# A change to a kernel

A Trainium2 kernel in Tile for eight cores. Each change is traced through the code before it is run; then its result is given, and at the end why.

## The inputs

From the reference program:

~~~python
kernel_name = 'mk_flamingo_gated_d2_seqx_r2_693188'
~~~

The reference program's inputs, by name, type and shape, before any split over the cores:

~~~text
x: bfloat16 [2, 2048, 512]
ctx_768: bfloat16 [2, 128, 384]
g_xattn: bfloat16 [2]
g_ffn: bfloat16 [2]
L0_xattn_Wq: bfloat16 [512, 512]
L0_xattn_bq: bfloat16 [512]
L0_xattn_Wkv: bfloat16 [1024, 384]
L0_xattn_bkv: bfloat16 [1024]
L0_xattn_Wo: bfloat16 [512, 512]
L0_xattn_bo: bfloat16 [512]
L0_ffn_w_router: bfloat16 [512]
L0_ffn_W_qkv: bfloat16 [1536, 512]
L0_ffn_W_out: bfloat16 [512, 512]
L0_ffn_g1: bfloat16 [512]
L0_ffn_g2: bfloat16 [512]
L0_ffn_W1: bfloat16 [1365, 512]
L0_ffn_W2: bfloat16 [1365, 512]
L0_ffn_W3: bfloat16 [512, 1365]
L1_xattn_Wq: bfloat16 [512, 1024]
L1_xattn_Wk: bfloat16 [384, 1024]
L1_xattn_Wv: bfloat16 [384, 1024]
L1_xattn_Wo: bfloat16 [1024, 512]
L1_xattn_bo: bfloat16 [512]
L1_ffn_w1: bfloat16 [2048, 512]
L1_ffn_conv_w: bfloat16 [2048, 1, 3]
L1_ffn_conv_b: bfloat16 [2048]
L1_ffn_w2: bfloat16 [512, 2048]
~~~

## The kernel

This version passes the check below. Parts that the changes do not touch are left out, as marked.

~~~python
import numpy as np
import ml_dtypes
import concourse.bass as bass
from concourse import mybir
from concourse.masks import make_identity
F32, BF, I16 = mybir.dt.float32, mybir.dt.bfloat16, mybir.dt.int16
ALU = mybir.AluOpType
ACT = mybir.ActivationFunctionType
AX = mybir.AxisListType
GROUP = [list(range(8))]
TINY = 1.2e-38
NEG = -1.0e30
ALL8 = ("core_a", "core_b", "hbm")
def input_shard_spec():
    return {
        "x": ("core_a", ("core_b", "hbm"), None),
        "ctx_768": ("core_a", None, None),
        "L0_ffn_W_qkv": (ALL8, None),
        "L0_ffn_W_out": (ALL8, None),
        "L1_ffn_w1": (ALL8, None),
        "L1_ffn_w2": (None, ALL8),
    }
def _core_table():
    t = np.zeros((8, 128, 72), np.float32)
    for c in range(8):
        b, r = divmod(c, 4)
        t[c, :, 0] = b == 0
        t[c, :, 1] = b == 1
        for rr in range(4):
            for k in range(4):
                t[c, :, 2 + rr * 4 + k] = TINY if rr < r else 0.0
                t[c, :, 18 + rr * 4 + k] = rr != r
                t[c, :, 34 + rr * 4 + k] = NEG if rr == r else 0.0
        if r > 0:
            t[c, :, 50 + c - 1] = 1.0
        if r < 3:
            t[c, :, 58 + c + 1] = 1.0
        for a in range(2):
            f = a * 91 + np.arange(91)
            t[c, :91, 66 + a] = (f < 169) | (c == 7)
    return t.reshape(8 * 128, 72)
def _causal_table():
    t = np.zeros((8, 128, 256), np.float32)
    for c in range(8):
        q = 64 * (c % 4) + np.arange(128) % 64
        t[c] = np.where(np.arange(256)[None, :] <= q[:, None], 0.0, NEG)
    return t.reshape(8 * 128, 256).astype(ml_dtypes.bfloat16)
def _const_table():
    ind0 = np.zeros((128, 4, 128), np.float32)
    ind1 = np.zeros((128, 8, 128), np.float32)
    for j in range(4):
        for e in range(4):
            ind0[32 * j + e, e] = -1.0
    for j in range(2):
        for e in range(8):
            ind1[64 * j + e, e] = -1.0
    return np.concatenate([ind0.reshape(128, -1), ind1.reshape(128, -1)], 1).astype(ml_dtypes.bfloat16)
def kernel(tc, ins, outs):
    nc = tc.nc
    ins = {k: v[:] for k, v in ins.items()}
    V, S, G, PE = nc.vector, nc.scalar, nc.gpsimd, nc.tensor
    out = outs[0]
    pid = nc.partition_id()
    b4 = (pid // 4) * 4
    import contextlib
    es = contextlib.ExitStack()
    if True:
# ... lines 68 to 73 left out
        def pb(shape, dt=F32):
            return psB.tile(shape, dt, name="pb", tag="B")
        def pvv(shape, dt=F32):
            return psV.tile(shape, dt, name="pv", tag="V")
        def pt_(shape, dt=F32):
            return psT.tile(shape, dt, name="pt", tag="T")
        turn = [0]
        def pm_(shape, dt=F32):
            turn[0] = (turn[0] + 1) % 6
            return (pb, pvv, pb, pvv, pb, pt_)[turn[0]](shape, dt)
        def pc(shape, dt=F32):
            return psC.tile(shape, dt, name="pc", tag="C")
        flip = [0]
        def evac(o, i):
            flip[0] ^= 1
            if flip[0]:
                V.tensor_copy(o, i)
            else:
                S.copy(o, i)
    cst_d = nc.inline_tensor(_const_table(), name="cst_tab")
    tab_d = nc.inline_tensor(_core_table(), name="core_tab")
    cau_d = nc.inline_tensor(_causal_table(), name="causal_tab")
    def body(fast):
        x_sb = wk.tile([128, 4, 512], BF, name="x_sb", tag="xs")
        nc.sync.dma_start(out=x_sb[:], in_=ins["x"][0].rearrange("(t p) d -> p t d", p=128))
        ctx_sb = cp.tile([128, 384], BF, name="ctx_sb")
        nc.scalar.dma_start(out=ctx_sb[:], in_=ins["ctx_768"][0])
        l0n = wk.tile([128, 7168], BF, name="l0n", tag="A")
        wq0n = l0n[:, 0:2048].rearrange("p (t d) -> p t d", t=4)
        wo0n = l0n[:, 2048:4096].rearrange("p (t d) -> p t d", t=4)
        wkvn = l0n[:, 4096:7168].rearrange("p (t d) -> p t d", t=8)
        nc.sync.dma_start(out=wq0n, in_=ins["L0_xattn_Wq"].rearrange("(t p) d -> p t d", p=128))
        nc.scalar.dma_start(out=wkvn, in_=ins["L0_xattn_Wkv"].rearrange("(t p) d -> p t d", p=128))
        nc.sync.dma_start(out=wo0n, in_=ins["L0_xattn_Wo"].rearrange("(t p) d -> p t d", p=128))
        cst = cp.tile([128, 1536], BF, name="cst")
        nc.sync.dma_start(out=cst[:], in_=cst_d[:, :])
        ind0 = cst[:, 0:512].rearrange("p (e c) -> p e c", e=4)
        ind1 = cst[:, 512:1536].rearrange("p (e c) -> p e c", e=8)
        tab = cp.tile([128, 72], F32, name="tab")
        nc.sync.dma_start(out=tab[:], in_=tab_d[bass.ds(pid * 128, 128), :])
        cau = cp.tile([128, 256], BF, name="cau")
        nc.sync.dma_start(out=cau[:], in_=cau_d[bass.ds(pid * 128, 128), :])
        vec = cp.tile([32, 128], BF, name="vec")
        nc.scalar.dma_start(out=vec[0:4, :], in_=ins["L0_xattn_bq"].rearrange("(t p) -> t p", p=128))
# ... lines 118 to 122 left out
        bv_row = wk.tile([1, 512], BF, name="bv_row", tag="hs")
        nc.scalar.dma_start(out=bv_row[:].rearrange("o (t j d) -> o t j d", t=4, j=4), in_=bkv_v[1].unsqueeze(0))
        bo0 = wk.tile([1, 512], BF, name="bo0", tag="rr")
        nc.scalar.dma_start(out=bo0[:], in_=ins["L0_xattn_bo"].unsqueeze(0))
        bo1 = cp.tile([1, 512], BF, name="bo1")
        nc.scalar.dma_start(out=bo1[:], in_=ins["L1_xattn_bo"].unsqueeze(0))
        cwn = cp.tile([16, 384], BF, name="cwn")
        nc.scalar.dma_start(out=cwn[:], in_=ins["L1_ffn_conv_w"].rearrange("(t p) o k -> t (p o k)", p=128))
        gsb = cp.tile([128, 4], BF, name="gsb")
        nc.scalar.dma_start(out=gsb[:, 0:2], in_=ins["g_xattn"].unsqueeze(0).broadcast_to([128, 2]))
        nc.scalar.dma_start(out=gsb[:, 2:4], in_=ins["g_ffn"].unsqueeze(0).broadcast_to([128, 2]))
        wr_bc = cp.tile([128, 512], BF, name="wr_bc")
        nc.scalar.dma_start(out=wr_bc[:], in_=ins["L0_ffn_w_router"].unsqueeze(0).broadcast_to([128, 512]))
        w12n = wk.tile([128, 2, 1024], BF, name="w12n", tag="x1b")
        w1n = w12n[:, 0, :].rearrange("p (a d) -> p a d", a=2)
        w2n = w12n[:, 1, :].rearrange("p (a d) -> p a d", a=4)
        nc.sync.dma_start(out=w1n, in_=ins["L1_ffn_w1"].rearrange("(t p) d -> p t d", p=128))
        nc.sync.dma_start(out=w2n, in_=ins["L1_ffn_w2"].rearrange("(t p) c -> p t c", p=128))
        n2 = wk.tile([128, 2304], BF, name="n2", tag="att", bufs=2)
        qkvn = n2[0:96, 0:1024].rearrange("p (a d) -> p a d", a=2)
        outn = n2[0:64, 1024:1536]
        f3n = n2[:, 1536:1536 + 728].rearrange("p (t f) -> p t f", t=4)
        n1 = wk.tile([128, 2048], BF, name="n1", tag="att", bufs=2)
        f1n = n1[0:91, 0:1024].rearrange("p (a d) -> p a d", a=2)
        f2n = n1[0:91, 1024:2048].rearrange("p (a d) -> p a d", a=2)
        nc.sync.dma_start(out=qkvn, in_=ins["L0_ffn_W_qkv"].rearrange("(t p) d -> p t d", p=96))
        nc.sync.dma_start(out=outn, in_=ins["L0_ffn_W_out"][:, :])
        f0 = pid * 169
        nc.sync.dma_start(out=f1n, in_=ins["L0_ffn_W1"][bass.ds(f0, 182), :].rearrange("(a p) d -> p a d", p=91))
        nc.sync.dma_start(out=f2n, in_=ins["L0_ffn_W2"][bass.ds(f0, 182), :].rearrange("(a p) d -> p a d", p=91))
        nc.sync.dma_start(out=f3n, in_=ins["L0_ffn_W3"][:, bass.ds(f0, 182)].rearrange("(t p) f -> p t f", p=128))
        wk1 = wk.tile([128, 3, 1024], BF, name="wk1", tag="kvA")
        nc.sync.dma_start(out=wk1[:], in_=ins["L1_xattn_Wk"].rearrange("(t p) e -> p t e", p=128))
        wv1 = wk.tile([128, 3, 1024], BF, name="wv1", tag="kvB")
        nc.sync.dma_start(out=wv1[:], in_=ins["L1_xattn_Wv"].rearrange("(t p) e -> p t e", p=128))
        wqo1 = wk.tile([128, 8192], BF, name="wqo1", tag="E")
        wq1 = wqo1[:, 0:4096].rearrange("p (t e) -> p t e", t=4)
        wo1 = wqo1[:, 4096:8192].rearrange("p (t e) -> p t e", t=8)
        nc.sync.dma_start(out=wq1, in_=ins["L1_xattn_Wq"].rearrange("(t p) e -> p t e", p=128))
        nc.sync.dma_start(out=wo1, in_=ins["L1_xattn_Wo"].rearrange("(t p) e -> p t e", p=128))
        idb = cp.tile([128, 128], BF, name="idb")
        make_identity(nc, idb[:])
        idf = cp.tile([128, 128], F32, name="idf")
        make_identity(nc, idf[:])
        ones = cp.tile([128, 128], BF, name="ones")
        V.memset(ones[:], 1.0)
        onesf = cp.tile([128, 128], F32, name="onesf")
        V.memset(onesf[:], 1.0)
        tri = cp.tile([128, 128], F32, name="tri")
        G.memset(tri[:], 0.0)
        G.affine_select(out=tri[:], in_=tri[:], compare_op=ALU.is_ge, fill=TINY, base=0,
                        pattern=[[-1, 128]], channel_multiplier=1)
        iot = cp.tile([128, 256], BF, name="iot")
        G.iota(iot[:], pattern=[[1, 256]], base=0, channel_multiplier=0, allow_small_or_imprecise_dtypes=True)
        mxp = cp.tile([128, 4, 128], BF, name="mxp")
        V.memset(mxp[:], 0.0)
        mxp1 = mxp
        mhalf = cp.tile([128, 4], F32, name="mhalf")
        V.memset(mhalf[:], -0.5)
        def rsq(out_ap, in_ap):
            G.tensor_tensor(out_ap, in_ap, mhalf[0:in_ap.shape[0], 0:in_ap.shape[1]], ALU.pow)
        def rstd_of(var_ap, shape, eps, name):
            w = wk.tile([shape[0], 2, shape[1]], F32, name=name + "r")
            G.tensor_scalar(w[:, 0, :], var_ap, eps, None, ALU.add)
            rsq(w[:, 1, :], w[:, 0, :])
            return w[:, 1, :]
        def stats(xt, P, n, name):
            st = wk.tile([P, n, 6], F32, name=name + "st")
            mv = wk.tile([P, n, 2], F32, name=name + "mv")
            for t in range(n):
                V.bn_stats(st[:, t, :], xt[:, t, :])
                V.bn_aggr(mv[:, t, :], st[:, t, :])
            return mv
        def to_T(src, n, name):
            dst = wk.tile([128, 4, n * 128], BF, name=name, tag="uT")
            for t in range(n):
                p = pm_([128, 4, 128], BF)
                for d in range(4):
                    PE.transpose(p[:, d, :], src[:, t, d * 128:(d + 1) * 128], idb[:])
                evac(dst[:, :, t * 128:(t + 1) * 128], p[:])
            return dst
        l0t = wk.tile([128, 7168], BF, name="l0t", tag="C")
        def wT(src, nrow, ncol, dst):
            for r in range(0, nrow, 2):
                nn = min(2, nrow - r)
                p = pm_([128, ncol, nn * 128], BF)
                for i in range(nn):
                    for c in range(ncol):
                        PE.transpose(p[:, c, i * 128:(i + 1) * 128], src[:, r + i, c * 128:(c + 1) * 128], idb[:])
                evac(dst[:, :, r * 128:(r + nn) * 128], p[:])
            return dst
        mv0 = stats(x_sb, 128, 4, "ln0")
        r0 = rstd_of(mv0[:, :, 1], [128, 4], 1e-5, "ln0e")
        u0 = wk.tile([128, 4, 512], BF, name="u0", tag="ub")
        for t in range(4):
            V.tensor_scalar(u0[:, t, :], x_sb[:, t, :], mv0[:, t, 0:1], r0[:, t:t + 1], ALU.subtract, ALU.mult)
        cT_ps = pm_([128, 3, 128], BF)
        for c in range(3):
            PE.transpose(cT_ps[:, c, :], ctx_sb[:, c * 128:(c + 1) * 128], idb[:])
        cT = cp.tile([128, 3, 128], BF, name="cT")
# ... lines 223 to 225 left out
        for r in range(0, 8, 2):
            p = pm_([128, 3, 256], BF)
            for i in range(2):
                for c in range(3):
# ... lines 230 to 235 left out
        tg = cp.tile([128, 4], F32, name="tg")
        S.activation(tg[:], gsb[:], ACT.Tanh)
        tx0, tx1, tf0, tf1 = (tg[:, i:i + 1] for i in range(4))
        vt_ps = pm_([128, 32], BF)
        PE.transpose(vt_ps[:, :], vec[:], idb[0:32, 0:32])
        vt = cp.tile([128, 32], F32, name="vt")
        V.tensor_copy(vt[:], vt_ps[:, :])
        bqT, g1T, g2T, cbT, bkT = vt[:, 0:4], vt[:, 4:8], vt[:, 8:12], vt[:, 12:28], vt[:, 28:32]
        cwT_ps = pm_([128, 3, 16], BF)
        for k in range(3):
            PE.transpose(cwT_ps[:, k, :], cwn[:].rearrange("t (p k) -> t k p", k=3)[:, k, :], idb[0:16, 0:16])
        cwT = cp.tile([128, 3, 16], F32, name="cwT")
        V.tensor_copy(cwT[:], cwT_ps[:])
        sc0 = float(1.0 / np.sqrt(32.0))
        kT0 = wk.tile([128, 4, 128], BF, name="kT0", tag="kT0")
        for e in range(4):
            p = pm_([128, 128])
            for c in range(3):
                PE.matmul(p[:, :], lhsT=kvv[:, c, 0, e * 128:(e + 1) * 128], rhs=cT[:, c, :], start=c == 0, stop=c == 2)
            V.tensor_scalar(kT0[:, e, :], p[:, :], bkT[:, e:e + 1], None, ALU.add)
        v0 = wk.tile([128, 16, 33], BF, name="v0", tag="v0")
        V.memset(v0[:, :, 32:33], 1.0)
        p = pm_([128, 512])
        for c in range(3):
            PE.matmul(p[:, :], lhsT=cT[:, c, :], rhs=kvv[:, c, 1, :],
# ... lines 261 to 263 left out
        qT0 = [wk.tile([128, 512], BF, name="qT0", tag="qo", bufs=8) for _ in range(4)]
        for e in range(4):
            p = pm_([128, 512])
            for d in range(4):
                PE.matmul(p[:, :], lhsT=wq0T[:, d, e * 128:(e + 1) * 128], rhs=u0T[:, d, :], start=d == 0, stop=d == 3)
            V.tensor_scalar(qT0[e][:], p[:, :], bqT[:, e:e + 1], sc0, ALU.add, ALU.mult)
        def exchange(o, i, how, pat, stream=None):
            with tc.collective(replica_groups=GROUP, shared_outs=[o], sems=1, stream=stream) as cc:
                inc = cc.remote_dma_broadcast_einops(o, i, remote_sem=cc.sems[0], **{how: pat})
                cc.wait_inc(cc.sems[0], inc, acquire=[o])
        wqo = wk.tile([128, 8192], BF, name="wqo", tag="B")
        wqkvT = wqo[:, 0:6144].rearrange("p (t c) -> p t c", t=4)
        woutT = wqo[:, 6144:8192].rearrange("p (t c) -> p t c", t=4)
        fw2T = wk.tile([128, 4, 1456], BF, name="fw2T", tag="D")
        fw3T = wk.tile([91, 16, 512], BF, name="fw3T", tag="A")
        fw1T = wk.tile([128, 4, 1456], BF, name="fw1T", tag="C")
        shr = wk.tile([128, 768 + 256 + 728 * 2 + 1024], BF, name="shr", tag="m4b")
        s_qkv = shr[:, 0:768].rearrange("p (t c) -> p t c", t=4)
        p = pm_([128, 4, 192], BF)
        for d in range(4):
            for a in range(2):
                PE.transpose(p[:, d, a * 96:(a + 1) * 96], qkvn[:, a, d * 128:(d + 1) * 128], idb[0:96, 0:96])
        evac(s_qkv, p[:])
        s_out = shr[:, 768:1024].rearrange("p (t c) -> p t c", t=4)
        p = pm_([128, 4, 64], BF)
        for d in range(4):
            PE.transpose(p[:, d, :], outn[:, d * 128:(d + 1) * 128], idb[0:64, 0:64])
        evac(s_out, p[:])
        s_f = []
        for off, src in ((1024, f1n), (1752, f2n)):
            s = shr[:, off:off + 728].rearrange("p (t c) -> p t c", t=4)
            p = pm_([128, 4, 2, 92], BF)
            for d in range(4):
                for a in range(2):
                    PE.transpose(p[:, d, a, 0:91], src[:, a, d * 128:(d + 1) * 128], idb[0:91, 0:91])
            evac(s.rearrange("p t (a c) -> p t a c", a=2), p[:, :, :, 0:91])
            s_f.append(s)
        s_f3 = shr[0:91, 2480:3504].rearrange("p (t c) -> p t c", t=2)
        p = pm_([91, 2, 512], BF)
        for a in range(2):
            for d in range(4):
# ... lines 305 to 312 left out
        def send_weights(grp):
            with tc.collective(replica_groups=GROUP, shared_outs=[g[0] for g in grp], sems=len(grp), stream="w" if fast else None) as cc:
                incs = [cc.remote_dma_broadcast_einops(o, i, remote_sem=cc.sems[k], repeat=pat) for k, (o, i, pat) in enumerate(grp)]
                for k, g in enumerate(grp):
                    cc.wait_inc(cc.sems[k], incs[k], acquire=[g[0]])
        send_weights(groups[0])
        if fast:
            send_weights(groups[1])
        wsum = wk.tile([128, 2], F32, name="wsum")
        V.tensor_reduce(wsum[:, 0:1], w1n, AX.XY, ALU.add, apply_absolute_value=True)
        V.tensor_reduce(wsum[:, 1:2], w2n, AX.XY, ALU.add, apply_absolute_value=True)
        wsa = wk.tile([128, 8, 2], F32, name="wsa")
        exchange(wsa[:], wsum[:], "repeat", "R p f -> S p R f", stream="q" if fast else None)
        ws2 = wk.tile([128, 2], F32, name="ws2")
        V.reduce_sum(ws2[:], wsa[:].rearrange("p r f -> p f r"), AX.X)
        p = pm_([128, 2])
        PE.matmul(p[:, :], lhsT=onesf[:], rhs=ws2[:], start=True, stop=True)
        sw = cp.tile([128, 2], F32, name="sw")
        V.tensor_scalar(sw[:], p[:, :], 1.0 / (2048 * 512), 1e-5, ALU.mult, ALU.max)
        hsw = wk.tile([128, 2, 2], F32, name="hsw")
        V.tensor_scalar(hsw[:, 0, :], sw[:], 0.5, None, ALU.mult)
        V.tensor_scalar(hsw[:, 1, :], sw[:], -0.5, None, ALU.mult)
        wqs = [wk.tile([128, 1024], BF, name="wqb0", tag="f512", bufs=3), wk.tile([128, 1024], BF, name="wqb1", tag="sbc")]
        for k in range(2):
            a = wk.tile([128, 1024], BF, name="wqa", tag="f512", bufs=3)
            V.tensor_scalar(a[:], w12n[:, k, :], hsw[:, 1, k:k + 1], None, ALU.is_lt)
            V.scalar_tensor_tensor(wqs[k][:], w12n[:, k, :], hsw[:, 0, k:k + 1], a[:], ALU.is_gt, ALU.subtract)
        s_w1 = wk.tile([128, 4, 256], BF, name="s_w1")
        p = pm_([128, 4, 256], BF)
        for d in range(4):
            for a in range(2):
                PE.transpose(p[:, d, a * 128:(a + 1) * 128], wqs[0][:, a * 512 + d * 128:a * 512 + (d + 1) * 128], idb[:])
        evac(s_w1[:], p[:])
        s_w2 = wk.tile([128, 2, 512], BF, name="s_w2")
        p = pm_([128, 2, 512], BF)
        for c in range(2):
            for d in range(4):
                PE.transpose(p[:, c, d * 128:(d + 1) * 128], wqs[1][:, d * 256 + c * 128:d * 256 + (c + 1) * 128], idb[:])
        evac(s_w2[:], p[:])
        rcs = cp.tile([128, 2, 64], F32, name="rcs")
        def attention(qT, kT, v, dh, ind, mxt, name):
            oT = []
            nj, ne = 128 // dh, 16 * dh // 128
            if not fast:
                maxT = wk.tile([128, 512], BF, name=name + "maxT", tag="maxT")
                pm = pt_([128, 512], BF)
                for t in range(4):
# ... lines 360 to 367 left out
                    yield oT
                S.copy(maxT[:], pm[:, :])
            gc = 4 * dh // 128
            def scores(g):
                att = wk.tile([128, 4, 512], BF, name=name + "att", tag="att", bufs=2)
                for i in range(4):
                    p = pb([128, 512])
                    e, j = divmod(g * 4 + i, nj)
                    js = slice(j * dh, (j + 1) * dh)
                    PE.matmul(p[:, :], lhsT=kT[js, e, :], rhs=qT[e][js, :], start=True, stop=fast)
                    if not fast:
                        PE.matmul(p[:, :], lhsT=ind[js, e, :], rhs=maxT[js, :], start=False, stop=True)
                    S.activation(att[:, i, :], p[:, :], ACT.Exp)
                return att
            def values(g, att):
                ons = []
                for t in range(4):
                    po = pvv([128, 4, dh + 1])
                    for i in range(4):
                        PE.matmul(po[:, i, :], lhsT=att[:, i, t * 128:(t + 1) * 128], rhs=v[:, g * 4 + i, :], start=True, stop=True)
                    rc = rcs[:, dh // 64, g * 16 + t * 4:g * 16 + t * 4 + 4].unsqueeze(2)
                    V.reciprocal(rc, po[:, :, dh:dh + 1])
                    on = wk.tile([128, 4, dh], BF, name=name + "on", tag="on", bufs=6)
                    V.tensor_tensor(on[:], po[:, :, 0:dh], rc.to_broadcast([128, 4, dh]), ALU.mult)
                    ons.append(on[:].rearrange("p h d -> p (h d)"))
                return ons
            def turned(ons):
                pt = pt_([128, gc, 512], BF)
                for t in range(4):
                    for c in range(gc):
                        PE.transpose(pt[:, c, t * 128:(t + 1) * 128], ons[t][:, c * 128:(c + 1) * 128], idb[:])
                o = wk.tile([128, gc, 512], BF, name=name + "oT", tag="oT", bufs=4)
                evac(o[:], pt[:])
                oT.extend(o[:, c, :] for c in range(gc))
# ... lines 402 to 424 left out
        x1 = cp.tile([128, 4, 512], F32, name="x1")
# ... lines 426 to 431 left out
        x1b = wk.tile([128, 4, 512], BF, name="x1b", tag="x1b")
        S.copy(x1b[:], x1[:])
        sc1 = 0.125
        kT1 = cp.tile([128, 8, 128], BF, name="kT1")
# ... lines 436 to 442 left out
        v1 = cp.tile([128, 16, 65], BF, name="v1")
# ... lines 444 to 451 left out
        nwsum = wk.tile([128, 1], F32, name="nwsum")
# ... lines 453 to 456 left out
        sown = cp.tile([128, 4], F32, name="sown")
        x2 = x1
        for t in range(4):
            jk = wk.tile([128, 512], F32, name="jk", tag="f512", bufs=3)
# ... lines 461 to 463 left out
        sall = cp.tile([128, 8, 4], F32, name="sall")
        exchange(sall[:], sown[:], "repeat", "R p f -> S p R f")
        l2 = wk.tile([128, 6, 4], F32, name="l2")
# ... lines 467 to 476 left out
        u2 = wk.tile([128, 4, 512], BF, name="u2", tag="ub")
        qT1 = [wk.tile([128, 512], BF, name="qT1", tag="qo", bufs=8) for _ in range(8)]
        sel = wk.tile([128, 4], F32, name="sel")
        def dense():
# ... lines 481 to 494 left out
            cf = wk.tile([128, 4], F32, name="cf")
            V.tensor_scalar(cf[:], sel[:], -1.0, 1.0, ALU.mult, ALU.add)
            V.tensor_scalar(cf[:], cf[:], tx1, None, ALU.mult)
            for t in range(4):
# ... lines 499 to 501 left out
                PE.matmul(p[:, :], lhsT=ones[0:1, :], rhs=bo1[:], start=False, stop=True)
                V.scalar_tensor_tensor(x2[:, t, :], p[:, :], cf[:, t:t + 1], x2[:, t, :], ALU.mult, ALU.add)
                yield
        dn = dense()
        def fill(n):
            for _ in range(n):
                next(dn, None)
        ms = contextlib.ExitStack()
        ms.enter_context(tc.manual_schedule(engines={mybir.EngineType.PE}))
        sj = wk.tile([128, 16], F32, name="sj")
        V.tensor_copy(sj[:].rearrange("p (r t) -> p r t", r=4), sall[:, bass.ds(b4, 4), :])
        V.tensor_tensor(sj[:], sj[:], tab[:, 18:34], ALU.mult)
        V.tensor_tensor(sj[:], sj[:], tab[:, 34:50], ALU.add)
        sb_ps = pc([128, 512])
        for t in range(4):
            PE.transpose(sb_ps[:, t * 128:(t + 1) * 128], sown[:, t:t + 1].to_broadcast([128, 128]), idf[:])
        s_bc = wk.tile([128, 512], F32, name="s_bc", tag="sbc")
        V.tensor_copy(s_bc[:], sb_ps[:, :])
        rk = pc([128, 4])
        zr = wk.tile([1, 4], BF, name="zr")
        V.memset(zr[:], 0.0)
        PE.matmul(rk[:, :], lhsT=ones[0:1, :], rhs=zr[:], start=True, stop=False)
        def count(M):
            for i in range(4):
                PE.matmul(rk[:, i:i + 1], lhsT=M[:, i * 128:(i + 1) * 128], rhs=ones[:, 0:1], start=False, stop=False)
        for t in range(4):
            M = wk.tile([128, 512], BF, name="M", tag="M", bufs=3)
# ... lines 529 to 532 left out
            if t < 3:
                V.tensor_scalar(M[:, (t + 1) * 128:], s_bc[:, (t + 1) * 128:], sown[:, t:t + 1], TINY, ALU.subtract, ALU.is_lt)
            count(M)
        fill(2)
        for k in range(16):
            if k % 3 == 2:
                fill(1)
            M = wk.tile([128, 512], BF, name="M", tag="M", bufs=3)
            V.tensor_scalar(M[:], s_bc[:], sj[:, k:k + 1], tab[:, 2 + k:3 + k], ALU.subtract, ALU.is_lt)
            count(M)
        PE.matmul(rk[:, :], lhsT=ones[0:1, :], rhs=zr[:], start=False, stop=True)
        P = wk.tile([128, 4, 256], BF, name="P", tag="P")
# ... lines 545 to 547 left out
        snd = wk.tile([128, 8, 4, 64], BF, name="snd", tag="kvB")
# ... lines 549 to 557 left out
        rcv = wk.tile([128, 8, 4, 64], BF, name="rcv", tag="m4b")
        exchange(rcv[:].rearrange("p r d s -> p r (d s)"), snd[:].rearrange("p r d s -> p r (d s)"), "rearrange", "R p S f -> S p R f")
        fill(2)
        PT = cp.tile([64, 4, 512], BF, name="PT")
        for g in range(0, 4, 2):
            Pp = pc([64, 2, 512], BF)
            for t in range(4):
                for i in range(2):
                    PE.transpose(Pp[:, i, t * 128:(t + 1) * 128], P[:, t, (g + i) * 64:(g + i + 1) * 64], idb[:])
            S.copy(PT[:, g:g + 2, :], Pp[:])
        fill(1)
        px = pc([64, 512])
# ... lines 570 to 572 left out
        x1s = wk.tile([64, 1, 512], F32, name="x1s")
        V.tensor_copy(x1s[:, 0, :], px[:, :])
        mvs = stats(x1s, 64, 1, "lns")
        rs2w = wk.tile([64, 4], F32, name="rs2w")
        G.tensor_scalar(rs2w[:, 0:1], mvs[:, 0, 1:2], 1.0 + 1e-6, 1e-11, ALU.mult, ALU.add)
        G.tensor_scalar(rs2w[:, 1:2], mvs[:, 0, 1:2], 1e-5, None, ALU.add)
        rsq(rs2w[:, 2:4], rs2w[:, 0:2])
        fill(2)
        hs1 = wk.tile([64, 512], BF, name="hs1", tag="hs")
        V.tensor_scalar(hs1[:], x1s[:, 0, :], mvs[:, 0, 0:1], rs2w[:, 2:3], ALU.subtract, ALU.mult)
        us = wk.tile([64, 512], F32, name="us")
        V.tensor_scalar(us[:], x1s[:, 0, :], mvs[:, 0, 0:1], rs2w[:, 3:4], ALU.subtract, ALU.mult)
        def ms_of(src, name):
            st = wk.tile([64, 6], F32, name=name + "st")
            mv = wk.tile([64, 2], F32, name=name + "mv")
            V.bn_stats(st[:], src)
            V.bn_aggr(mv[:], st[:])
            m2 = wk.tile([64, 1], F32, name=name + "m2")
            V.scalar_tensor_tensor(m2[:], mv[:, 0:1], mv[:, 0:1], mv[:, 1:2], ALU.mult, ALU.add)
            return rstd_of(m2[:], [64, 1], 1e-6, name + "e")
        def small_T(src, name, gT=None):
            p = pc([128, 4, 64], BF)
            for d in range(4):
                PE.transpose(p[:, d, :], src[:, d * 128:(d + 1) * 128], idb[0:64, 0:64])
            dst = wk.tile([128, 4, 64], BF, name=name)
            if gT is None:
                V.tensor_copy(dst[:], p[:])
            else:
                V.tensor_tensor(dst[:], p[:], gT.unsqueeze(2).to_broadcast([128, 4, 64]), ALU.mult)
            return dst
        hT = small_T(hs1, "hT", g1T)
        hall = wk.tile([128, 8, 256], BF, name="hall", tag="kvB")
        exchange(hall[:], hT[:].rearrange("p d s -> p (d s)"), "repeat", "R p f -> S p R f")
        hb = wk.tile([128, 4, 4, 64], BF, name="hb", tag="hb")
        V.tensor_copy(hb[:].rearrange("p d r s -> p r d s"), hall[:, bass.ds(b4, 4), :].rearrange("p r (d s) -> p r d s", d=4))
        hbv = hb[:].rearrange("p d r s -> p d (r s)")
        qTm = wk.tile([128, 4, 64], BF, name="qTm")
# ... lines 610 to 615 left out
        kvm = wk.tile([128, 2, 1024], BF, name="kvm", tag="xs")
# ... lines 617 to 630 left out
        mm = wk.tile([128, 8], F32, name="mm")
        pm = wk.tile([128, 8, 256], BF, name="pm", tag="kvB")
        ssum = wk.tile([128, 8], F32, name="ssum")
        for j in range(4):
            p = pc([128, 2, 256])
            PE.matmul(p[:, :, :], lhsT=idb[:], rhs=cau[:].unsqueeze(1).to_broadcast([128, 2, 256]), start=True, stop=False)
            for e in range(4):
                hh, pr = e % 2, e // 2
                js = slice(j * 32, (j + 1) * 32)
                PE.matmul(p[64 * hh:64 * hh + 64, pr, :], lhsT=qTm[js, e, :], rhs=kTm[js, e, :], start=False, stop=e >= 2)
            V.reduce_max(mm[:, j * 2:j * 2 + 2], p[:], AX.X, negate=True)
            for i in range(2):
                ii = j * 2 + i
                S.activation(pm[:, ii, :], p[:, i, :], ACT.Exp, bias=mm[:, ii:ii + 1], accum_out=ssum[:, ii:ii + 1])
        fill(3)
        rsum = wk.tile([128, 8], F32, name="rsum")
        V.reciprocal(rsum[:], ssum[:])
        pmT = wk.tile([128, 2, 8, 128], BF, name="pmT", tag="m4b")
# ... lines 649 to 653 left out
        def pv_out(pT, nk, v, dh, rsm, woT, ne, name, bias=None):
# ... lines 655 to 664 left out
            on = wk.tile([128, npr, nj, dh], BF, name=name + "on")
            V.tensor_tensor(on[:], po[:], rsm[:].rearrange("p (j r) -> p r j", j=nj).unsqueeze(3).to_broadcast([128, npr, nj, dh]), ALU.mult)
            pt = pc([128, npr, 128], BF)
            for pr in range(npr):
                PE.transpose(pt[:, pr, :], on[:, pr].rearrange("p j d -> p (j d)"), idb[:])
            oT = wk.tile([128, ne, 64], BF, name=name + "oT_s", tag="v0")
            V.tensor_copy(oT[:], pt[:].rearrange("p r (h q) -> p (r h) q", h=2))
            y = pc([64, 512])
            for e in range(ne):
                PE.matmul(y[:, :], lhsT=oT[:, e, :], rhs=woT[:, e, :], start=e == 0, stop=(e == ne - 1 and bias is None))
            if bias is not None:
                PE.matmul(y[:, :], lhsT=ones[0:1, 0:64], rhs=bias[:], start=False, stop=True)
            return y
        xa = pv_out(pmT, 2, lambda k, h: vm[:, k, h * 32:(h + 1) * 32], 32, rsum, woutT, 4, "m")
        rr = wk.tile([64, 512], F32, name="rr", tag="rr")
        V.tensor_tensor(rr[:], xa[:, :], us[:], ALU.add)
        rr2 = ms_of(rr[:], "rm2")
        fill(2)
        hs2 = wk.tile([64, 512], BF, name="hs2", tag="hs")
        V.tensor_scalar(hs2[:], rr[:], rr2, None, ALU.mult)
        h2T = small_T(hs2, "h2T", g2T)
        gT = wk.tile([91, 16, 64], BF, name="gT", tag="sbc")
        for hf in range(2):
# ... lines 688 to 695 left out
            th = wk.tile([91, 8, 64], F32, name="th", tag="f512", bufs=3)
            S.activation(th[:], p1[:], ACT.Tanh, scale=0.5)
            sl = wk.tile([91, 8, 64], F32, name="sl", tag="f512", bufs=3)
            V.scalar_tensor_tensor(sl[:], th[:], 1.0, p1[:], ALU.add, ALU.mult)
            V.scalar_tensor_tensor(gT[:, hf * 8:hf * 8 + 8, :], sl[:], 0.5, p2[:], ALU.mult, ALU.mult)
        xf = pc([64, 512])
        for f in range(16):
            PE.matmul(xf[:, :], lhsT=gT[:, f, :], rhs=fw3T[:, f, :], start=f == 0, stop=f == 15)
        V.tensor_tensor(rr[:], xf[:, :], rr[:], ALU.add)
        fill(1)
        x2s = x1s
        V.scalar_tensor_tensor(x2s[:, 0, :], rr[:], tg[0:64, 2:3], x1s[:, 0, :], ALU.mult, ALU.add)
        dl = us
        V.tensor_tensor(dl[:], rr[:], us[:], ALU.subtract)
        V.tensor_scalar(dl[:], dl[:], tg[0:64, 2:3], None, ALU.mult)
        w1qT = wk.tile([128, 4, 2048], BF, name="w1qT", tag="B")
        w2qT = wk.tile([128, 16, 512], BF, name="w2qT", tag="C")
        with tc.collective(replica_groups=GROUP, shared_outs=[w1qT[:], w2qT[:]], sems=2, stream="q" if fast else None) as cc:
            i1 = cc.remote_dma_broadcast_einops(w1qT[:], s_w1[:], remote_sem=cc.sems[0], repeat="R p t c -> S p t (R c)")
            i2 = cc.remote_dma_broadcast_einops(w2qT[:], s_w2[:], remote_sem=cc.sems[1], repeat="R p k d -> S p (R k) d")
            cc.wait_inc(cc.sems[0], i1, acquire=[w1qT[:]])
            cc.wait_inc(cc.sems[1], i2, acquire=[w2qT[:]])
        mvs2 = stats(x2s, 64, 1, "lns2")
        rs2 = rstd_of(mvs2[:, :, 1], [64, 1], 1e-5, "lns2e")
        u2s = wk.tile([64, 512], BF, name="u2s", tag="hs")
# ... lines 721 to 727 left out
        qTs = wk.tile([128, 8, 64], BF, name="qTs", tag="kT0")
        V.tensor_scalar(qTs[:], p[:], sc1, None, ALU.mult)
        fill(1)
        mms = wk.tile([128, 8], F32, name="mms")
        sms = wk.tile([128, 8, 128], F32, name="sms", tag="m4b")
        pms = wk.tile([128, 8, 128], BF, name="pms", tag="hb")
        for j in range(2):
# ... lines 735 to 740 left out
            V.reduce_max(mms[:, jr], p[:], AX.X)
            V.tensor_tensor(sms[:, jr, :], p[:], mms[:, jr].unsqueeze(2).to_broadcast([128, 4, 128]), ALU.subtract)
            S.activation(pms[:, jr, :], sms[:, jr, :], ACT.Exp)
        p = pc([128, 8, 128], BF)
        for i in range(8):
            PE.transpose(p[:, i, :], pms[:, i, :], idb[:])
        pmsT = wk.tile([128, 1, 8, 128], BF, name="pmsT", tag="P")
        evac(pmsT[:, 0], p[:])
        son = wk.tile([128, 4, 2, 64], BF, name="son")
        rss = wk.tile([128, 2, 4, 1], F32, name="rss")
        for j in range(2):
# ... lines 752 to 756 left out
            V.reciprocal(rss[:, j], po[:, :, 64:65])
            V.tensor_tensor(son[:, :, j, :], po[:, :, 0:64], rss[:, j].to_broadcast([128, 4, 64]), ALU.mult)
        pt = pc([128, 4, 128], BF)
        for pr in range(4):
            PE.transpose(pt[:, pr, :], son[:, pr].rearrange("p j d -> p (j d)"), idb[:])
        soT = wk.tile([128, 8, 64], BF, name="soT", tag="v0")
# ... lines 763 to 767 left out
        dlb = wk.tile([64, 512], BF, name="dlb", tag="hs")
        V.scalar_tensor_tensor(dlb[:], ys[:, :], tg[0:64, 1:2], dl[:], ALU.mult, ALU.add)
        fill(100)
        dall = wk.tile([64, 8, 512], BF, name="dall", tag="kvA")
        exchange(dall[:], dlb[:], "repeat", "R p f -> S p R f")
        db = wk.tile([64, 4, 512], BF, name="db", tag="x1b")
        V.tensor_copy(db[:], dall[:, bass.ds(b4, 4), :])
        mv3 = wk.tile([128, 4, 2], F32, name="mv3")
        xq = wk.tile([128, 4, 512], BF, name="xq", tag="ub")
        x3 = x2
        xqT = wk.tile([128, 4, 512], BF, name="xqT", tag="uT")
        hsb = wk.tile([128, 16, 514], BF, name="hsb", tag="A")
        r3 = wk.tile([128, 3, 4], F32, name="r3")
        for t in range(4):
            p = pm_([128, 512])
            for g in range(4):
                PE.matmul(p[:, :], lhsT=PT[:, g, t * 128:(t + 1) * 128], rhs=db[:, g, :], start=g == 0, stop=g == 3)
            V.tensor_tensor(x3[:, t, :], p[:, :], x2[:, t, :], ALU.add)
        def ln_quant(ts):
            for t in ts:
                st = wk.tile([128, 6], F32, name="st3", tag="st3", bufs=2)
                V.bn_stats(st[:], x3[:, t, :])
                V.bn_aggr(mv3[:, t, :], st[:])
            t0, t1 = ts[0], ts[-1] + 1
            G.tensor_scalar(r3[:, 0, t0:t1], mv3[:, t0:t1, 1], 1e-5, None, ALU.add)
            rsq(r3[:, 1, t0:t1], r3[:, 0, t0:t1])
            V.scalar_tensor_tensor(r3[:, 2, t0:t1], mv3[:, t0:t1, 0], -1.0, r3[:, 1, t0:t1], ALU.mult, ALU.mult)
            am = wk.tile([128, 2, 2], F32, name="am", tag="am", bufs=2)
            xcs = []
            for t in ts:
                xc = wk.tile([128, 512], F32, name="xc", tag="f512", bufs=3)
                xcs.append(xc)
                S.activation(xc[:], x3[:, t, :], ACT.Identity, scale=r3[:, 1, t:t + 1], bias=r3[:, 2, t:t + 1])
                V.tensor_reduce(am[:, 0, t - t0:t - t0 + 1], xc[:], AX.X, ALU.max, apply_absolute_value=True)
            V.tensor_scalar(am[:, 1, :], am[:, 0, :], 1e-5, 1.0 / 127.0, ALU.max, ALU.mult)
            V.reciprocal(am[:, 0, :], am[:, 1, :])
            for t, xc in zip(ts, xcs):
                i = t - t0
                xi = wk.tile([128, 512], I16, name="xi", tag="M", bufs=3)
# ... lines 807 to 812 left out
        def ffn_in(h, c):
            hc = slice(h * 256, h * 256 + 256)
            p = pm_([128, 2, 256])
            for i in range(2):
                for d in range(4):
                    PE.matmul(p[:, i, :], lhsT=w1qT[:, d, (c + i) * 128:(c + i + 1) * 128], rhs=xqT[:, d, hc], start=d == 0, stop=d == 3)
            o = hsb[:, c:c + 2, 1 + h * 256:257 + h * 256]
            if h or c % 4:
                S.mul(o, p[:], sw[:, 0:1])
            else:
                V.tensor_scalar(o, p[:], sw[:, 0:1], None, ALU.mult)
        ln_quant((0, 1))
# ... lines 825 to 827 left out
        hsd = wk.tile([128, 9], BF, name="hsd")
        V.tensor_copy(hsd[:, 0:8:2], xqT[:, :, 0])
        V.tensor_copy(hsd[:, 1:8:2], xqT[:, :, 511])
        okr = wk.tile([128, 2, 128], F32, name="okr")
# ... lines 832 to 834 left out
        okc = wk.tile([128, 2], F32, name="okc")
        V.reduce_sum(okc[:, 0:1], okr[:, 1, :], AX.X)
        V.tensor_scalar(hsd[:, 8:9], okc[:, 0:1], -1.0, 128.0, ALU.mult, ALU.add)
        hal = wk.tile([128, 8, 9], BF, name="hal")
        exchange(hal[:], hsd[:], "repeat", "R p f -> S p R f")
        xh = wk.tile([128, 4, 3], BF, name="xh")
        V.tensor_copy(xh[:, :, 1], xqT[:, :, 256])
        hv = hal[:, :, 0:8].rearrange("p r (d e) -> p d e r", e=2)
        for side, col in ((0, 50), (1, 58)):
            hm = wk.tile([128, 4, 8], F32, name="hm", tag="hm", bufs=2)
            V.tensor_tensor(hm[:], hv[:, :, 1 - side, :], tab[:, col:col + 8].unsqueeze(1).to_broadcast([128, 4, 8]), ALU.mult)
            hr = wk.tile([128, 4], F32, name="hr", tag="hr", bufs=2)
            V.reduce_sum(hr[:], hm[:], AX.X)
            V.tensor_copy(xh[:, :, 2 * side], hr[:])
        dg = wk.tile([128, 16, 3, 128], BF, name="dg", tag="D")
# ... lines 850 to 863 left out
        if fast:
# ... lines 865 to 867 left out
            bad = cp.tile([1, 1], mybir.dt.int32, name="bad")
            V.tensor_copy(bad[:], pbad[0:1, :])
        ssb = wk.tile([128, 16, 512], BF, name="ssb", tag="E")
        q2 = ssb
        al = wk.tile([128, 4], F32, name="al")
        mx = [[wk.tile([128, 2, 256], BF, name="mxa", tag="oT", bufs=4) for _ in range(2)] for _ in range(2)]
        def conv(h, c):
            hc = slice(h * 256, h * 256 + 256)
            mxa, mna = mx[h]
            Em = V
            p = pm_([128, 2, 256])
            for i in range(2):
                for k in range(3):
                    PE.matmul(p[:, i, :], lhsT=dg[:, c + i, k, :], rhs=hsb[:, c + i, k + h * 256:k + h * 256 + 256],
                              start=k == 0, stop=k == 2)
            for i in range(2):
                S.activation(ssb[:, c + i, hc], p[:, i, :], ACT.Silu, bias=cbT[:, c + i:c + i + 1])
            cur = ssb[:, c:c + 2, hc]
            if c == 2:
                V.tensor_tensor(mxa[:], ssb[:, 0:2, hc], cur, ALU.max)
                Em.tensor_tensor(mna[:], ssb[:, 0:2, hc], cur, ALU.min)
            elif c > 2:
                V.tensor_tensor(mxa[:], mxa[:], cur, ALU.max)
                Em.tensor_tensor(mna[:], mna[:], cur, ALU.min)
        def merge(h):
            mxa, mna = mx[h]
            V.scalar_tensor_tensor(mxa[:], mna[:], -1.0, mxa[:], ALU.mult, ALU.max)
            V.tensor_tensor(mxa[:, 0, :], mxa[:, 0, :], mxa[:, 1, :], ALU.max)
        def scales(h):
            mxa = mx[h][0]
            p = pc([128, 2, 128], BF)
            for t in range(2):
                PE.transpose(p[:, t, :], mxa[:, 0, t * 128:(t + 1) * 128], idb[:])
            a2 = wk.tile([128, 3, 2], F32, name="a2", tag="a2", bufs=2)
            V.reduce_max(a2[:, 0, :], p[:], AX.X)
            V.tensor_scalar(a2[:, 1, :], a2[:, 0, :], 1e-5, 1.0 / 127.0, ALU.max, ALU.mult)
            V.reciprocal(a2[:, 2, :], a2[:, 1, :])
            V.tensor_scalar(al[:, h * 2:h * 2 + 2], a2[:, 1, :], sw[:, 1:2], tf1, ALU.mult, ALU.mult)
            return a2
        def quant(h, a2):
            hc = slice(h * 256, h * 256 + 256)
            p = pc([128, 256])
            for t in range(2):
                PE.transpose(p[:, t * 128:(t + 1) * 128], a2[:, 2, t:t + 1].to_broadcast([128, 128]), idf[:])
            scb = wk.tile([128, 256], F32, name="scb", tag="scb", bufs=2)
            V.tensor_copy(scb[:], p[:, :])
            for c in range(0, 16, 2):
                qi = wk.tile([128, 2, 256], I16, name="qi", tag="qo", bufs=8)
                (G if c in ((2, 8, 14) if h else (2, 6, 10, 12, 14)) else V).tensor_tensor(qi[:], ssb[:, c:c + 2, hc], scb[:].unsqueeze(1).to_broadcast([128, 2, 256]), ALU.mult)
                if h and c % 4 != 2:
                    S.copy(q2[:, c:c + 2, hc], qi[:])
                else:
                    V.tensor_copy(q2[:, c:c + 2, hc], qi[:])
        for c in range(0, 16, 2):
            conv(0, c)
            ffn_in(1, c)
        merge(0)
        conv(1, 0)
        conv(1, 2)
        a20 = scales(0)
        conv(1, 4)
        conv(1, 6)
        quant(0, a20)
        for c in range(8, 16, 2):
            conv(1, c)
        merge(1)
        outb = wk.tile([128, 4, 512], BF, name="outb", tag="xs")
        ogs = [wk.tile([128, 2, 8, 512], BF, name="oga", tag=tag) for tag in ("B", "A")]
        orow = out.rearrange("b (r t p) d -> t p (b r) d", r=4, t=4, p=128)
        def w2out(t):
            p = pm_([128, 512])
            for c in range(16):
                PE.matmul(p[:, :], lhsT=q2[:, c, t * 128:(t + 1) * 128], rhs=w2qT[:, c, :], start=c == 0, stop=c == 15)
            V.scalar_tensor_tensor(outb[:, t, :], p[:, :], al[:, t:t + 1], x3[:, t, :], ALU.mult, ALU.add)
            og = ogs[t // 2][:, t % 2]
            exchange(og, outb[:, t, :], "repeat", "R p f -> S p R f")
            nc.sync.dma_start(out=orow[t], in_=og)
        a21 = scales(1)
        w2out(0)
        quant(1, a21)
        w2out(1)
        w2out(2)
        w2out(3)
        ms.close()
        return bad
    bad = body(True)
    with tc.If(nc.values_load(bad[0:1, 0:1], min_val=0, max_val=1 << 20) > 0):
        body(False)
    es.close()
~~~

## The check

Each version is built for the chip and then run in the instruction-level simulator with its race detector on. The run must end, and the outputs must be finite and agree with the reference within bounds. A version can fail by a data race, a semaphore race, a deadlock, NaN or inf, wrong values, a read of memory that it has not written, or a refusal by the build. The simulator fills memory that was never written with NaN and refuses most reads of bytes that still belong to an earlier tile. Tile gives a tile its slot at its first write; tiles of one tag take their slots in the order in which the code first writes them, while other ready work may be reordered; a deadlock over slots is found when the kernel is built.

## Change 1, to the kernel above

~~~diff
--- before.py
+++ after.py
@@ -2,7 +2,9 @@
 import ml_dtypes
 import concourse.bass as bass
 from concourse import mybir
+from concourse.libnrt import PhysicalAddress
 from concourse.masks import make_identity
+from concourse.replica_groups import get_dma_mask_from_physical, logical_to_physical_core_id
 F32, BF, I16 = mybir.dt.float32, mybir.dt.bfloat16, mybir.dt.int16
 ALU = mybir.AluOpType
 ACT = mybir.ActivationFunctionType
@@ -934,21 +936,55 @@
         outb = wk.tile([128, 4, 512], BF, name="outb", tag="xs")
         ogs = [wk.tile([128, 2, 8, 512], BF, name="oga", tag=tag) for tag in ("B", "A")]
         orow = out.rearrange("b (r t p) d -> t p (b r) d", r=4, t=4, p=128)
-        def w2out(t):
-            p = pm_([128, 512])
-            for c in range(16):
-                PE.matmul(p[:, :], lhsT=q2[:, c, t * 128:(t + 1) * 128], rhs=w2qT[:, c, :], start=c == 0, stop=c == 15)
-            V.scalar_tensor_tensor(outb[:, t, :], p[:, :], al[:, t:t + 1], x3[:, t, :], ALU.mult, ALU.add)
+        pw = [None] * 4
+        def mm(t, c0=0, c1=16):
+            if c0 == 0:
+                pw[t] = pm_([128, 512])
+            for c in range(c0, c1):
+                PE.matmul(pw[t][:, :], lhsT=q2[:, c, t * 128:(t + 1) * 128], rhs=w2qT[:, c, :], start=c == 0, stop=c == 15)
+            if c1 == 16:
+                V.scalar_tensor_tensor(outb[:, t, :], pw[t][:, :], al[:, t:t + 1], x3[:, t, :], ALU.mult, ALU.add)
+        cc = None
+        if fast:
+            tail = tc.collective(replica_groups=GROUP, shared_outs=[og[:] for og in ogs], sems=4)
+            cc = tail.__enter__()
+        def send(t):
             og = ogs[t // 2][:, t % 2]
-            exchange(og, outb[:, t, :], "repeat", "R p f -> S p R f")
-            nc.sync.dma_start(out=orow[t], in_=og)
+            if not fast:
+                exchange(og, outb[:, t, :], "repeat", "R p f -> S p R f")
+                nc.sync.dma_start(out=orow[t], in_=og)
+                return
+            for arm in tc.SwitchCoreId([mybir.EngineType.Pool], n=128):
+                r = arm.logical % 8
+                me = arm.pa.phys
+                dst = logical_to_physical_core_id(arm.logical - r)
+                pa = PhysicalAddress.from_phys(dst)
+                if r:
+                    cc.remote_dma(og[:, r, :], outb[:, t, :], remote_sem=cc.sems[t], pid=pa.pnc,
+                                  routing_id=pa.rid, dma_engine_mask=get_dma_mask_from_physical(me, dst))
+                else:
+                    if t == 0:
+                        cc.wait_entry_barrier(synchronizes=[ogs[0][:]])
+                    n = sum(bin(get_dma_mask_from_physical(logical_to_physical_core_id(arm.logical + k), dst)).count("1")
+                            for k in range(1, 8))
+                    cc.wait_inc(cc.sems[t], n, acquire=[ogs[t // 2][:]])
+            nc.sync.dma_start(out=orow[t][:, 1:8], in_=og[:, 1:8])
+            nc.scalar.dma_start(out=orow[t][:, 0], in_=outb[:, t, :])
+        mm(0)
         a21 = scales(1)
-        w2out(0)
-        quant(1, a21)
-        w2out(1)
-        w2out(2)
-        w2out(3)
+        mm(1, 0, 8)
         ms.close()
+        send(0)
+        with tc.manual_schedule(engines={mybir.EngineType.PE}):
+            quant(1, a21)
+            mm(1, 8, 16)
+        send(1)
+        mm(2)
+        send(2)
+        mm(3)
+        send(3)
+        if fast:
+            tail.__exit__(None, None, None)
         return bad
     bad = body(True)
     with tc.If(nc.values_load(bad[0:1, 0:1], min_val=0, max_val=1 << 20) > 0):
~~~

### Trace

1. The hunks in order.
 - Imports: `PhysicalAddress`, `get_dma_mask_from_physical` and `logical_to_physical_core_id` are added. No memory is touched.
 - `w2out` becomes `mm(t, c0, c1)`. It uses PSUM tiles from `pm_`, held in `pw[t]`, and `q2`, `w2qT`, `outb`, `al` and `x3`.
 - In the fast body one collective, `tail`, with four semaphores, shares both `ogs` tiles (tags "B" and "A").
 - `send(t)`: the slow body keeps the old `exchange` and output DMA. The fast body has a Pool switch over core ids, a `remote_dma` to one core, a wait on that core, and two output DMAs.
 - Order: `mm(0)`, `scales(1)`, half of `mm(1)`, `ms.close()`, `send(0)`, a new manual block with `quant(1)` and the second half, then sends and matmuls in turn, then the exit of `tail`.

2. Names. `mm` was earlier a `[128, 8]` tile, and `def mm` rebinds it. Does an earlier use see the function? The printed uses, `V.reduce_max(mm[:, ...])` and `bias=mm[:, ii:ii + 1]`, run inline before the `def`. `cc` was bound in the body by the collective for `w1qT`; it is rebound by `cc = None` and then by `tail.__enter__()`, and `exchange` binds its own `cc`. The names resolve.

3. Matmul halves. `mm(1, 0, 8)` runs c = 0..7 with `start=c == 0` at 0 only. `mm(1, 8, 16)` skips the allocation and runs c = 8..15, with stop at 15. Does anything clear the has_written bits between them? `quant(1)` takes `pc([128, 256])` from psC, and its transposes write F32 there. The Trainium skill page on PSUM says that a `first_mm` clears the whole bank on the quadrants written. `pw[1]` is a different live tile, and two live PSUM tiles do not share a bank, so its bits stay. Each output column gets 16 contributions, as before.

4. The first half against the quantised data. `mm(1, 0, 8)` reads `q2[:, 0:8, 128:256]`, and t = 1 covers columns 128..255. Is that `quant(1)` territory? `quant(h)` uses `hc = slice(h*256, h*256+256)`, so h = 0 covers columns 0..255, which are tokens t = 0 and 1. `quant(0, a20)` has already been issued. t = 2 and 3 need `quant(1)`, and `mm(2)` follows it. `al[:, 1]` comes from `scales(0)`, while `al[:, 2]` and `al[:, 3]` come from `scales(1)`. All of these are written before use.

5. PSUM slots. At `mm(1, 0, 8)`, `pw[0]` is released by its `scalar_tensor_tensor`, already issued at c1 == 16. `pw[1]` stays live through `quant(1)`, which needs only a psC slot. `scales(1)` also uses `pc` and finishes with it in `V.reduce_max`. The next `pm_` call is `mm(2)`, after `pw[1]` has been read. No slot is waited on by a holder that waits for it.

6. The `ogs` slots. Tag "B" last held `w1qT`: 4 * 2048 * 2 = 16384 bytes. Tag "A" last held `hsb`: 16 * 514 * 2 = 16448 bytes. `oga` is 2 * 8 * 512 * 2 = 16384 bytes and fits both. `w1qT` is last read in `ffn_in(1, 14)`, and `hsb` in `conv(1, 14)`. Both stand before the collective in the code, so their release does not depend on the tail. No cycle appears.

7. The slow body. `fast` False takes `exchange` and `nc.sync.dma_start(out=orow[t], in_=og)` and returns. That is the former path with another position relative to `ms.close()`. `cc` stays None and is not used.

8. Senders, by core.
 - Core 0, r = 0: it takes the else arm, makes the entry-barrier wait at t = 0, then `cc.wait_inc(cc.sems[t], n, ...)`.
 - Core 1, r = 1: `dst` is logical 0, and it writes `og[:, 1, :]` on core 0.
 - Core 3: it writes `og[:, 3, :]` on core 0.
 - Core 7: it writes `og[:, 7, :]` on core 0.
 So row r of core 0's `og` comes from core r. `orow` has its third axis as `(b r)`, of size 2 * 4 = 8, with index 4b + r = core id. Placement on core 0 agrees with the former exchange. Row 0 of `og` is written by no one; core 0 sends row 0 of the output straight from `outb[:, t, :]`.

9. The count. `n` sums the number of set bits in the mask for k = 1..7 at r = 0, over the same (source, destination) pairs that the senders use. Each `cc.sems[t]` serves one t. Whether each engine in the mask adds one for this call is builder behaviour that is not printed. The skill's DMA page describes one strongly ordered +1 from each participating engine's last descriptor, which is the shape the sum has. No mismatch can be shown.

10. Entry order. Can a sender write core 0's `og` while core 0 still reads `w1qT` or `hsb`? `cc.wait_entry_barrier` is called explicitly only in the r = 0 arm. Whether `remote_dma` makes its own entry wait is not visible; the existing broadcasts likewise make no explicit call. This stays an open question and carries no weight.

11. What cores 1 to 7 hold in `og`. After the switch, outside any arm, stand
 `nc.sync.dma_start(out=orow[t][:, 1:8], in_=og[:, 1:8])` and
 `nc.scalar.dma_start(out=orow[t][:, 0], in_=outb[:, t, :])`.
 The switch names only `mybir.EngineType.Pool`, and the sync and scalar DMAs, standing outside any arm, run on every core. Who writes `og[:, 1:8]` on core 3? Previously `exchange(..., "repeat", "R p f -> S p R f")` delivered all eight rows to every core S. Now every `remote_dma` has `dst = logical - r`, which is core 0 for the whole group. No printed line writes `og` on core 3: there is no memset, no local copy and no remote write.

12. Following that read on core 3, t = 0. `og` is `ogs[0][:, 0]` in tag "B". Per partition, rows 1..7 are 7 * 512 * 2 = 7168 bytes, from byte 1024 to byte 8192 of the slot. Those bytes were last written by the `w1qT` broadcast, and they belong to that earlier tile. The sync DMA reads them under `oga`. For t = 2 the same happens in tag "A", with the bytes left by `hsb`. `shared_outs` declares the tile to the collective, so the scheduler can give it a slot and order the DMA, but no bytes arrive. The check refuses most reads of bytes that still belong to an earlier tile.

13. Consequence if that read were let through. Core 3 would put leftover `w1qT` values in rows 1..7 of its output, and its own `outb`, block 3, in row 0. Core 3's output would be wrong. Only core 0 would have the right rows. That fault comes later than the read itself.

14. DMA legality. `og[:, 1:8]` is `[128, 7, 512]` with 512 contiguous elements, and `orow[t][:, 1:8]` matches it. `outb[:, t, :]` against `orow[t][:, 0]` is `[128, 512]` on both sides. Both destinations are DRAM, and the rows are disjoint. Nothing here is refused.

15. Weighing. The matmul split, slots, names and core 0's data path close on printed lines. The entry wait and increment convention stay unseen. The read in steps 11 and 12 occurs on seven cores on every schedule of the fast body, at the first `send(0)`. The wrong output of step 13 would follow only if the simulator tolerated it. The forecast is a refused read of `og` bytes on a core other than 0. The remaining doubt is whether the collective's declaration counts as a write and whether only core 0's output is compared.

Verdict before the run: it reads memory that it has not written, or goes out of bounds (chance of passing: 36 in 100).

### Result

The version read memory that it had not written, or went out of bounds.

~~~text
concourse.bass_interp.WorkerFailure: Worker process crashed during simulation: 2 (exit code 1), 3 (exit code 1), 4 (exit code 1), 5 (exit code 1), 6 (exit code 1), 8 (exit code 1)
Worker 2 raised RuntimeError: Attempt to read data for sbuf tensor oga_2568 (id: 263) accessed memory that's potentially conflicting with
- w1qT_1771 (line 713, id: 198)
(The other workers' errors are in this exception's `raised`, and on stderr.)
~~~

## Why change 1 failed

Another version passed the same check. Against the failing version:

~~~diff
--- before.py
+++ after.py
@@ -913,13 +913,18 @@
                 PE.transpose(p[:, t * 128:(t + 1) * 128], a2[:, 2, t:t + 1].to_broadcast([128, 128]), idf[:])
             scb = wk.tile([128, 256], F32, name="scb", tag="scb", bufs=2)
             V.tensor_copy(scb[:], p[:, :])
+            late = []
             for c in range(0, 16, 2):
                 qi = wk.tile([128, 2, 256], I16, name="qi", tag="qo", bufs=8)
-                (G if c in ((2, 8, 14) if h else (2, 6, 10, 12, 14)) else V).tensor_tensor(qi[:], ssb[:, c:c + 2, hc], scb[:].unsqueeze(1).to_broadcast([128, 2, 256]), ALU.mult)
-                if h and c % 4 != 2:
+                pool = c in ((2, 8, 14) if h else (2, 6, 10, 12, 14))
+                (G if pool else V).tensor_tensor(qi[:], ssb[:, c:c + 2, hc], scb[:].unsqueeze(1).to_broadcast([128, 2, 256]), ALU.mult)
+                if h == 0 and pool:
+                    late.append((q2[:, c:c + 2, hc], qi))
+                elif h and c % 4 != 2:
                     S.copy(q2[:, c:c + 2, hc], qi[:])
                 else:
                     V.tensor_copy(q2[:, c:c + 2, hc], qi[:])
+            return late
         for c in range(0, 16, 2):
             conv(0, c)
             ffn_in(1, c)
@@ -929,10 +934,12 @@
         a20 = scales(0)
         conv(1, 4)
         conv(1, 6)
-        quant(0, a20)
+        late = quant(0, a20)
         for c in range(8, 16, 2):
             conv(1, c)
         merge(1)
+        for o, qi in late:
+            S.copy(o, qi[:])
         outb = wk.tile([128, 4, 512], BF, name="outb", tag="xs")
         ogs = [wk.tile([128, 2, 8, 512], BF, name="oga", tag=tag) for tag in ("B", "A")]
         orow = out.rearrange("b (r t p) d -> t p (b r) d", r=4, t=4, p=128)
@@ -954,7 +961,7 @@
                 exchange(og, outb[:, t, :], "repeat", "R p f -> S p R f")
                 nc.sync.dma_start(out=orow[t], in_=og)
                 return
-            for arm in tc.SwitchCoreId([mybir.EngineType.Pool], n=128):
+            for arm in tc.SwitchCoreId([mybir.EngineType.Pool, mybir.EngineType.SP], n=128):
                 r = arm.logical % 8
                 me = arm.pa.phys
                 dst = logical_to_physical_core_id(arm.logical - r)
@@ -968,8 +975,8 @@
                     n = sum(bin(get_dma_mask_from_physical(logical_to_physical_core_id(arm.logical + k), dst)).count("1")
                             for k in range(1, 8))
                     cc.wait_inc(cc.sems[t], n, acquire=[ogs[t // 2][:]])
-            nc.sync.dma_start(out=orow[t][:, 1:8], in_=og[:, 1:8])
-            nc.scalar.dma_start(out=orow[t][:, 0], in_=outb[:, t, :])
+                    nc.sync.dma_start(out=orow[t][:, 0], in_=outb[:, t, :])
+                    nc.sync.dma_start(out=orow[t][:, 1:8], in_=og[:, 1:8])
         mm(0)
         a21 = scales(1)
         mm(1, 0, 8)
~~~

Hunks 3 and 4 bear on the fault; hunks 1 and 2 only delay some copies into `q2` and give them to `S`. The `r` arms of `send` push every block to `dst = logical_to_physical_core_id(arm.logical - r)`, which is core 0, so only core 0's `og` gains rows 1..7. Yet `nc.sync.dma_start(out=orow[t][:, 1:8], in_=og[:, 1:8])` stands after the switch and runs on all eight cores.

`cc.wait_inc` only declares a count, and it does so in the `r == 0` arm. A read after the join waits for the largest count over the arms, and the join pads the other cores up to it. Their wait is therefore met without data. On a core other than 0 the DMA then reads a slot of tag "B" whose bytes are still those of `w1qT`. The message names `oga_2568` against `w1qT_1771`. This DMA is the only line of the fast body that reads `ogs`, so it is the reader; whether t was 0 or 1 is not shown.

The deciding rule, that most reads of bytes that still belong to an earlier tile are refused, stands in the description of the check, and the message shows this read refused. Hunk 4 moves both output DMAs into the `r == 0` arm, and hunk 3 adds `mybir.EngineType.SP` so they can be issued there. This is a cure: the other cores no longer read `og`.

A chip (not run) would copy stale bytes, of `w1qT` for t = 0 and 1 and of `hsb` for t = 2 and 3, into `out` on cores 1 to 7. The passing kernel's fast body never writes `out` there, so harm depends on whether anything uses it, which is not printed.

The trace in hindsight. Steps 11 and 12 decided it: no write reaches `og` on a core other than 0, while the sync DMA runs on all of them. The recount holds: 7 * 512 * 2 = 7168 bytes, `w1qT` 16384, `hsb` 16448. Step 15 expected seven cores; the message lists six workers and leaves out 7, without saying why.

The result settles one doubt of step 15: declaring the tile in `shared_outs` does not count as a write for the simulator's check of reads. The passing version suggests that only core 0's `out` is compared. Step 13's second fault, wrong rows on core 3, is absent there because the fast body writes no output on that core. Steps 9 and 10 rested on unseen builder behaviour; the passing version keeps those lines.

To carry over. When a broadcast to all cores becomes a send to one core, check every later read of the receiving buffer: a read left after the core switch still runs on cores that receive nothing, and a padded semaphore count does not bring them data.
